# A change to a kernel

A Trainium2 kernel in raw Bass. Each change is traced through the code before it is run; then its result is given, and at the end why.

## The inputs

The reference program's inputs, by name, type and shape:

~~~text
x: float32 [2048, 256]
adj: float32 [2048, 2048]
L0_gnn_weight: float32 [256, 256]
L0_gnn_bias: float32 [256]
L0_gnn_node_w: float32 [256, 1]
L0_gnn_edge_w: float32 [256, 256]
L1_gnn_W_sa: float32 [256, 256]
L1_gnn_a_sa: float32 [1, 512]
L1_gnn_W_gcnb: float32 [256, 256]
L1_gnn_b_gcnb: float32 [256]
L1_gnn_Wa: float32 [1, 512]
L1_gnn_ba: float32 [1]
L1_gnn_Wb: float32 [1, 512]
L1_gnn_bb: float32 [1]
L2_gnn_weight: float32 [256, 256]
L3_gnn_W1: float32 [256, 512]
L3_gnn_b1: float32 [512]
L3_gnn_W2: float32 [512, 512]
L3_gnn_b2: float32 [512]
L3_gnn_W3: float32 [512, 256]
L3_gnn_b3: float32 [256]
~~~

## The kernel

This version passes the check below. Parts that the changes do not touch are left out, as marked.

~~~python
from contextlib import ExitStack
import numpy as np
import concourse.bass as bass
from concourse import mybir
F32 = mybir.dt.float32
F32R = mybir.dt.float32r
BF16 = mybir.dt.bfloat16
F16 = mybir.dt.float16
ALU = mybir.AluOpType
ACT = mybir.ActivationFunctionType
AX_X = mybir.AxisListType.X
RMAX = bass.bass_isa.ReduceOp.max
RADD = bass.bass_isa.ReduceOp.add
HI, LO = 0, 1
class Chain:
    def __init__(self, eng, sem):
        self.eng, self.sem, self.base, self.n = eng, sem, 0, 0
    def link(self, ins):
        ins.then_inc(self.sem, 1)
# ... lines 20 to 34 left out
def build(nc, x_in, adj_in, w0_in, b0_in, node_in, edge_in, wsa_in, asa_in, wg_in, bg_in,
          wa_in, ba_in, wb_in, bb_in, wl2_in, W1_in, b1_in, W2_in, b2_in, W3_in, b3_in, out):
    N, D = x_in.shape
    HID = W1_in.shape[1]
    P = 128
    T = N // P
    KD = D // P
    KH = HID // P
    CB = 512
    B = N // CB
    TB = CB // P
    HALF = N // 2
    BIG = 2.0 ** 53
    FAR = 1.0e38
    EPS = 1e-5
    SLOPE = 0.01
    XS = 2048.0
    TOP = 16384.0
# ... lines 53 to 58 stand in the diff
    AHEAD = 3
    STORED = T - TB
    ORDER = [t for k in range(TB) for t in (STORED + k, 3 * k, 3 * k + 1, 3 * k + 2)]
    ROW_BANK = (2, 3, 0, 1)
    P0 = [(what, b, f) for what, b in (("turn", 0), ("turn", 1), ("h", 0), ("turn", 2), ("h", 1), ("turn", 3), ("h", 2),
                                       ("h", 3)) for f in range(KD)]
# ... lines 65 to 71 stand in the diff
    TURN_BANK = (4, 5, 6, 6, 6, 7, 6, 6)
    AGG_EARLY = 8
    AGG_FIRST = (2, 2, 1, 1, 1, 1)
# ... lines 75 to 77 left out
    def banks_kept(t, last):
        return sum(len(kept_banks(r)) for r in range(t)) + sum(c <= last for c in kept_banks(t))
# ... lines 80 to 87 left out
                first_at[r, c] = at
        return first_at
    KEPT_FIRST = kept_places()
# ... lines 91 to 96 stand in the diff
        return v.rearrange("(a n) -> a n", a=1).to_broadcast([P, v.shape[0]])
    ctx = ExitStack()
    with ctx:
# ... lines 100 to 103 left out
        def sem(name):
            return ctx.enter_context(nc.semaphore(name))
        before = ExitStack()
# ... lines 107 to 110 left out
        before = ExitStack()
# ... lines 112 to 117 left out
        before = ExitStack()
        adjb = sb(before, "adjb", [P, AB, N], BF16)
        before.close()
        x16 = sb(ctx, "x16", [P, 2, T, D], F16)
        ident = sb(ctx, "ident", [P, P])
        identb = sb(ctx, "identb", [P, P], F16)
# ... lines 124 to 142 left out
        ROOM_B = KD * (2 * D + 6)
# ... lines 144 to 148 left out
        wgx = in_room(0, KD, D + 2)
        scr = in_room(KD * (D + 2), D)
        w16 = in_room(KD * (D + 2), KD * (D + 4)).bitcast(F16).rearrange("p (a k n) -> p a k n", a=2, k=KD)
        wsx = in_room(ROOM_B, KD, D + 4)
        arow = in_room(ROOM_B + KD * (D + 4), 2 * D)
        rowb = [in_room(first, N // 2).bitcast(BF16) for first in (ROOM_B, 0)]
# ... lines 155 to 162 left out
        fill = sb(lay0, "fill", [P, 2, N], BF16)
# ... lines 164 to 196 left out
        H = pair(lay1, "H", [P, T, D + 2])
# ... lines 198 to 231 left out
        ps = ctx.enter_context(nc.psum_tensor("ps", [P, 8, CB], F32))
        def bank(n, cols=CB):
            return ps[:, n, 0:cols]
        def agg_bank(layer, b, f):
            return 4 + f + (2 * (b % 2) if layer else 0)
        def bank16(n):
            return ps[:, n, :].bitcast(F16)
# ... lines 239 to 244 stand in the diff
            slot = t if t < STORED else t + AHEAD
            return G[:, slot, :].bitcast(F16)[:, part * HID + c0:part * HID + c0 + cols]
# ... lines 247 to 253 stand in the diff
        const_ready = sem("const_ready")
        w_ready = sem("w_ready")
# ... lines 256 to 262 left out
        adjT_landed = [sem(f"adjT_landed{k}") for k in range(AB)]
        row_landed, row_turned = ([sem(f"{name}{k}") for k in range(2)] for name in ("row_landed", "row_turned"))
        fill_ready, exp_done = sem("fill_ready"), sem("exp_done")
        p_hi, p_lo, sup_hi, sup_lo = sem("p_hi"), sem("p_lo"), sem("sup_hi"), sem("sup_lo")
        PT_landed = [sem(f"PT_landed{part}") for part in (HI, LO)]
        pv_mm, pv_read, xb_ready = sem("pv_mm"), sem("pv_read"), sem("xb_ready")
        y_normed = sem("y_normed")
# ... lines 270 to 274 left out
        conv_hi, conv_lo = sem("conv_hi"), sem("conv_lo")
# ... lines 276 to 298 left out
        def _(sp):
            x_tiles = x_in.rearrange("(t p) d -> p t d", p=P)
            sp.dma_start(x[:, 0:2, :], x_tiles[:, 0:2, :]).then_inc(x_first, 16)
            for c in range(B):
                tiles = slice(TB * c if c else 2, TB * c + TB)
                sp.dma_start(x[:, tiles, :], x_tiles[:, tiles, :]).then_inc(x_landed[c], 16)
                if c == 0:
                    sp.dma_start(we[:, :, :], w_tiles(edge_in)).then_inc(we_landed, 16)
# ... lines 307 to 319 stand in the diff
                sp.dma_start_transpose(adjT[:, 0, :, t * P:(t + 1) * P], adjb[:, t, :]).then_inc(adjT_landed[t], 16)
            def turn_later(t):
                k = ROW_AT[t]
                sp.wait_ge(row_landed[k], 16 * rows_at(k, t))
                sp.dma_start_transpose(adjT[:, t // TB, :, t % TB * P:(t % TB + 1) * P], rowb[k]) \
                    .then_inc(row_turned[k], 16)
            def turn_p(t, part):
                sp.wait_ge((p_hi, p_lo)[part], 2 * t + 2)
                wait_from(sp, pv_mm, t - 2)
                sp.dma_start_transpose(PT(part, t), (ph, pl)[part][:, :]).then_inc(PT_landed[part], 16)
            for t in range(AB):
# ... lines 331 to 334 left out
            sp.wait_ge(e_mm, B * T)
            for t in (TB, TB + 1):
                turn_later(t)
            sp.wait_ge(xb_ready, T)
            sp.dma_start(brow[:, :], vec_row(bg_in)).then_inc(bias1_landed, 16)
            for t in range(TB + 2, T):
                if t == 2 * TB:
                    sp.wait_ge(pv_mm, T)
                turn_later(t)
            for k in range(2):
                sp.wait_ge(row_turned[k], 16 * rows_at(k, T - 1))
            sp.dma_start(wlf[:, :, :], w_tiles(wl2_in)).then_inc(wt2_landed, 16)
            sp.wait_ge(l1_done, 4)
            sp.dma_start(W1f[:, :, :], w_tiles(W1_in)).then_inc(wh_landed, 16)
            sp.wait_ge(w_ready, 3)
            sp.dma_start(W2f[:, :, :], w_tiles(W2_in)).then_inc(wh_landed, 16)
            sp.dma_start(b1c[:, :], b1_in.rearrange("(k p) -> p k", p=P)).then_inc(wh_landed, 16)
            sp.dma_start(b2c[:, :], b2_in.rearrange("(k p) -> p k", p=P)).then_inc(wh_landed, 16)
            sp.dma_start(brow[:, :], vec_row(b3_in)).then_inc(wh_landed, 16)
            sp.wait_ge(h1_done, 4)
            sp.dma_start(W3f[:, :, :], w_tiles(W3_in)).then_inc(w3_landed, 16)
            with sp.Fori(0, T // 2) as i:
                for u in range(2):
                    sp.wait_ge(y_normed, 3 * T + 2 * i + u + 1)
                    sp.dma_start(out[bass.ds((2 * i + u) * P, P), :], ob[:, u, :]).then_inc(o_stored[u], 16)
            for u in range(2):
                sp.wait_ge(o_stored[u], 16 * (T // 2))
        @block.gpsimd
        def _(pool):
            own = Chain(pool, pool_own)
            for m in (ident, identb):
                own.link(nc.gpsimd.memset(m[:, :], 0.0))
                nc.gpsimd.affine_select(out=m[:, :], in_=m[:, :], compare_op=ALU.not_equal, fill=1.0, base=0,
# ... lines 368 to 380 left out
            def place_row0():
                pool.wait_ge(s_kept, banks_kept(1, -1))
                pool.wait_ge(p0_mm, P0_GROUPS)
                for c in range(1, B):
# ... lines 385 to 405 stand in the diff
                if t == TB:
                    pool.wait_ge(w16_ready, 1)
# ... lines 408 to 410 left out
                else:
                    pool.wait_ge(row_turned[k], 16 * (rows_at(k, t) - 1))
                nc.gpsimd.dma_start(rowb[k], adj_in[t * P:(t + 1) * P, :]).then_inc(row_landed[k], 16)
            def conv_high(t):
                pool.wait_ge(y_normed, t + 1)
                nc.gpsimd.tensor_scalar(x16[:, HI, t, :], x[:, t, :], XS, None, ALU.mult).then_inc(conv_hi, 1)
            for t in range(T):
# ... lines 418 to 424 stand in the diff
                if t >= T - 3:
                    conv_high(t)
# ... lines 427 to 430 left out
            def add_diagonal(b):
                pool.wait_ge(tm_ready, 2 * PAIRS * (b + 1))
                pool.wait_ge(agg_mm, KD * (b + 1))
                for k in range(TB):
                    nc.gpsimd.tensor_tensor(own_tile(b, k), own_tile(b, k), identb[:, :], ALU.add).then_inc(diag_added, 1)
            def take_diagonal(b):
                pool.wait_ge(agg_mm, KD * (B + b + 1))
                for k in range(TB):
                    nc.gpsimd.tensor_tensor(own_tile(b, k), own_tile(b, k), identb[:, :], ALU.subtract) \
                        .then_inc(diag_gone, 1)
            own.link(nc.gpsimd.tensor_scalar(dinv[:, :], deg[:, :], 1.0 / BIG, N + 1.0, ALU.mult, ALU.add))
# ... lines 442 to 484 left out
        def _(pe):
            mm = nc.tensor.matmul
            def project(to, s, cols, w, width, tiles=None):
                tiles = tiles or range(KD)
                for k in tiles:
                    for a, b in ((HI, HI), (HI, LO), (LO, HI)):
                        ins = mm(to, s[a][:, k, cols], w[b][:, k, 0:width],
# ... lines 492 to 495 left out
            def group0(n):
# ... lines 497 to 499 left out
                if n < P0_SUP:
                    what, b, f = P0[n]
                    if what == "turn":
                        for k in range(TB):
                            if k % 2 == 0:
                                pe.wait_ge(x_landed[b] if b or k else x_first, 16)
                            ins = nc.tensor.transpose(ps[:, to, k * P:(k + 1) * P],
                                                      x[:, b * TB + k, f * P:(f + 1) * P], ident[:, :])
                    else:
                        pe.wait_ge(we_ready, 1)
                        pe.wait_ge(p0_lo, P0.index(("turn", b, KD - 1)) + 1)
                        for k in range(KD):
                            for p, q in ((HI, HI), (HI, LO), (LO, HI)):
                                ins = mm(bank(to), wes[p][:, k, f * P:(f + 1) * P], xT0[q][:, k, b * CB:(b + 1) * CB],
                                         start=(k == 0 and (p, q) == (HI, HI)), stop=(k == KD - 1 and p == LO))
                else:
                    t = n - P0_SUP
                    pe.wait_ge(w_ready, 1)
                    ins = project(bank(to, D + 2), xT0, slice(t * P, (t + 1) * P), w0s, D + 2)
                ins.then_inc(p0_mm, 1)
# ... lines 520 to 522 left out
            def scores(t):
# ... lines 524 to 527 left out
                for c in range(B):
                    if t == 0:
                        pe.wait_ge(p0_lo, P0.index(("h", c, KD - 1)) + 1)
                    if c % 2 == 0:
                        wait_from(pe, e_read, 2 * (t - 1) + c // 2 + 1)
                    for m in range(TB * c, min(own, TB * c + TB)):
                        ins = nc.tensor.transpose(ps[:, c, (m - TB * c) * P:(m - TB * c + 1) * P],
                                                  kept[:, kept_at(m, t), :], ident[:, :])
                    first, last = max(own, TB * c), TB * c + TB
                    for k in range(KD) if first < last else ():
                        for p, q in ((HI, HI), (HI, LO), (LO, HI)):
                            ins = mm(ps[:, c, (first - TB * c) * P:CB],
                                     hT[p][:, k, t * P:(t + 1) * P], hT[q][:, k, first * P:last * P],
                                     start=(k == 0 and (p, q) == (HI, HI)), stop=(k == KD - 1 and p == LO))
                    ins.then_inc(e_mm, 1)
# ... lines 543 to 552 left out
            def weighted(t):
                u = t % 2
                wait_from(pe, pv_read, t - 1)
                for part in (HI, LO):
                    pe.wait_ge(PT_landed[part], 16 * (t + 1))
                for jt in range(T):
                    if t == 0 and jt % TB == 0:
                        pe.wait_ge(sup_lo, jt // TB + 1)
                    for part, c0 in ((HI, 0), (HI, D), (LO, 0)):
                        ins = mm(bank(6 + u, D), PT(part, t)[:, jt, :], sup[:, jt, c0:c0 + D],
                                 start=(jt == 0 and (part, c0) == (HI, 0)), stop=(jt == T - 1 and part == LO))
                ins.then_inc(pv_mm, 1)
            for n in range(P0_SUP):
                group0(n)
            scores(0)
            for n in range(P0_SUP, P0_GROUPS):
# ... lines 569 to 575 stand in the diff
                    weighted(SUMMED[t])
            def turn16(g):
                to = TURN_BANK[g]
# ... lines 579 to 586 left out
                    pe.wait_ge(t16_read, max(n for n in range(g) if TURN_BANK[n] == to) + 1)
                for i in range(2):
                    for part in (HI, LO):
                        for k in range(KD):
                            q = (2 * i + part) * KD + k
                            ins = nc.tensor.transpose(bank16(to)[:, q * P:(q + 1) * P],
                                                      x16[:, part, 2 * g + i, k * P:(k + 1) * P], identb[:, :])
                ins.then_inc(t16_mm, 1)
            def project16(g):
                if g == 0:
                    pe.wait_ge(w16_ready, 1)
                    pe.wait_ge(e_read, 2 * T)
                if g >= 2:
                    pe.wait_ge(p1_hi, 2 * g - 2)
                    pe.wait_ge(p1_lo, 2 * g - 2)
                    pe.wait_ge(ex_made, g - 1)
                pe.wait_ge(t16_read, g + 1)
                for t in (2 * g, 2 * g + 1):
                    for k in range(KD):
                        for p, q in ((HI, HI), (HI, LO), (LO, HI)):
                            ins = mm(bank(t % 4, D + 4), turned16(t, p, k), w16[:, q, k, :],
                                     start=(k == 0 and (p, q) == (HI, HI)), stop=(k == KD - 1 and p == LO))
                ins.then_inc(p1_mm, 1)
            def left_row(b):
# ... lines 611 to 617 left out
                for k in range(TB):
                    ins = nc.tensor.transpose(ps[:, 6 if b == 2 else 7, k * P:(k + 1) * P],
                                              ex[:, b * TB + k, 1:2].to_broadcast([P, P]), ident[:, :])
                ins.then_inc(sl_mm, 1)
            def aggregate_tiles(layer, b, f, jts):
                for jt in jts:
                    if jt == 0:
                        n = layer * B + b
                        if n == B + 1:
                            pe.wait_ge(g_ev, B * TB)
                        else:
                            wait_from(pe, agg_lo, (n - 1 if n <= B else n - 2) * KD + f + 1)
                    if f == 0 and isinstance(b, int) and b == 0:
                        pe.wait_ge(conv_lo, layer * T + jt + 1)
                    for part in (HI, LO):
                        ins = mm(bank(agg_bank(layer, b, f)), x16[:, part, jt, f * P:(f + 1) * P],
                                 adj(b, jt), start=(jt == 0 and part == HI),
                                 stop=(jt == T - 1 and part == LO))
                    if jt == T - 1:
                        ins.then_inc(agg_mm, 1)
            def aggregate(layer, b, f):
                aggregate_tiles(layer, b, f, range(T))
            def agg_early(*jts):
                for jt in jts:
                    if jt == 0:
                        pe.wait_ge(t16_read, 2)
                        for k in range(AB):
                            pe.wait_ge(adjT_landed[k], 16)
                    for f in range(KD):
                        aggregate_tiles(0, 0, f, (jt,))
# ... lines 648 to 655 stand in the diff
                turn16(g + 1)
                if g > 1:
                    project16(g)
# ... lines 659 to 661 left out
            project16(TURNS - 1)
            agg_early(TURNS - 2, TURNS - 1)
            left_row(1)
            def attend(b, pair):
                pe.wait_ge(es_lo, b * PAIRS + pair + 1)
                for jt in (2 * pair, 2 * pair + 1):
                    for k in range(TB):
                        if jt == 0 and b:
                            pe.wait_ge(z_ready, (b - 1) * TB + k + 1)
                        for p, q in ((HI, HI), (HI, LO), (LO, HI)):
                            ins = mm(bank(k, D + 2), es[p][:, (b * T + jt) % RE, k * P:(k + 1) * P], H[q][:, jt, :],
                                     start=(jt == 0 and (p, q) == (HI, HI)), stop=(jt == T - 1 and p == LO))
                ins.then_inc(e_used, 1)
            def neighbours(b):
                pe.wait_ge(agg_lo, (b + 1) * KD)
                for k in range(TB):
                    project(bank(G_BANK[k], D + 2), agg, slice(k * P, (k + 1) * P), wgs, D + 2).then_inc(g_mm, 1)
# ... lines 679 to 703 left out
            def out2(b):
                pe.wait_ge(w_ready, 3)
                for k in range(TB):
# ... lines 707 to 709 left out
                    project(bank(k, D), agg, slice(k * P, (k + 1) * P), wls, D).then_inc(o2_mm, 1)
# ... lines 711 to 721 left out
            def hidden1(b):
                pe.wait_ge(agg_lo, (2 * B + b + 1) * KD)
                for o in range(KH):
                    pe.wait_ge(h_f, 2 + b * KH + o - 1)
                    for k in range(KD):
                        for p, q in ((HI, HI), (HI, LO), (LO, HI)):
                            ins = mm(bank(o % 2), W1s[p][:, k, o * P:(o + 1) * P], agg[q][:, k, :],
                                     start=(k == 0 and (p, q) == (HI, HI)), stop=(k == KD - 1 and p == LO))
                    ins.then_inc(h_mm, 1)
            def rows(b, ws, width, last=False, uncounted=0, tiles=range(TB)):
                for k in tiles:
# ... lines 733 to 738 left out
                    for o in range(KH):
                        if k == 0:
                            pe.wait_ge(h_lo, 2 + b * KH + o + 1)
                        for p, q in ((HI, HI), (HI, LO), (LO, HI)):
                            ins = mm(bank(to, width), hh[p][:, o, k * P:(k + 1) * P], ws[q][:, o, :],
                                     start=(o == 0 and (p, q) == (HI, HI)), stop=(o == KH - 1 and p == LO))
                    ins.then_inc(r_mm, 1)
# ... lines 746 to 760 left out
            def hidden2(b, o):
                pe.wait_ge(h_f, 2 + (B + b - 1) * KH + o + 1)
                for jt in range(T):
                    for part in (HI, LO):
                        ins = mm(bank(4 + o), g16(jt, part, o * P, P), adj(b, jt),
                                 start=(jt == 0 and part == HI), stop=(jt == T - 1 and part == LO))
                ins.then_inc(h_mm, 1)
            for i, jt in enumerate(ORDER):
                pe.wait_ge(c3_lo, i + 1)
                for o in range(KH):
                    for part in (HI, LO):
                        ins = mm(bank(4 + o), g16(jt, part, o * P, P), adj(0, jt),
                                 start=(i == 0 and part == HI), stop=(i == T - 1 and part == LO))
                    if i == T - 1:
                        ins.then_inc(h_mm, 1)
# ... lines 776 to 781 left out
            for o in range(KH):
                pe.wait_ge(h_lo, 2 + (2 * B - 1) * KH + o + 1)
                for k in range(TB):
                    if o == 0 and k < 2:
                        pe.wait_ge(r_copied, 2 + (2 * B - 1) * TB + k - 1 - TB)
                    for p, q in ((HI, HI), (HI, LO), (LO, HI)):
                        ins = mm(bank(ROW_BANK[k], D), hh[p][:, o, k * P:(k + 1) * P], W3s[q][:, o, :],
                                 start=(o == 0 and (p, q) == (HI, HI)), stop=(o == KH - 1 and p == LO))
                    if o == KH - 1:
                        ins.then_inc(r_mm, 1)
            pe.drain().then_inc(h2_done, 1)
            for i, jt in enumerate(ORDER):
                pe.wait_ge(c3_lo, T + i + 1)
                for k in range(TB):
                    for part in (HI, LO):
                        ins = mm(bank(4 + k, D), adjT[:, 0, jt, k * P:(k + 1) * P], f16[:, jt, part * D:part * D + D],
                                 start=(i == 0 and part == HI), stop=(i == T - 1 and part == LO))
                    if i == T - 1:
                        ins.then_inc(o3_mm, 1)
            def out3(b, k):
                if not isinstance(b, int):
                    pe.wait_ge(o3_read, TB * b + k - TB + 1)
                for jt in range(T):
                    for part in (HI, LO):
                        ins = mm(bank(k, D), adjT[:, bass.ds(b, 1), jt, k * P:(k + 1) * P].rearrange("p a c -> p (a c)"),
                                 f16[:, jt, part * D:part * D + D], start=(jt == 0 and part == HI),
                                 stop=(jt == T - 1 and part == LO))
                ins.then_inc(o3_mm, 1)
# ... lines 810 to 815 left out
        def _(act):
# ... lines 817 to 819 left out
            run = nc.scalar.activation
            def group0(n):
                act.wait_ge(p0_mm, n + 1)
                if n < P0_SUP:
                    what, b, f = P0[n]
                    to = (xT0 if what == "turn" else hT)[HI][:, f, b * CB:(b + 1) * CB]
                    run(to, bank(4 + n % 4), ACT.Copy).then_inc(p0_hi, 1)
# ... lines 827 to 836 stand in the diff
                    first = max(TB * c, t + 1)
                    act.wait_ge(e_mm, B * t + c + 1)
                    at = kept_at(t, first)
                    to = kept[:, at:at + TB * c + TB - first, :].rearrange("p a b -> p (a b)")
                    run(to if t else em[:, 1, c * CB:c * CB + CB], ps[:, c, (first - TB * c) * P:CB], ACT.Copy) \
                        .then_inc(s_kept, 1)
            def exp_row(t):
                act.wait_ge(e_maxed, t + 1)
                run(em[:, t % 2, :], em[:, t % 2, :], ACT.Exp, bias=negm[:, t:t + 1], accum_out=Z[:, t:t + 1]) \
                    .then_inc(exp_done, 1)
            def p_high(t):
                wait_from(act, PT_landed[HI], 16 * t)
                act.wait_ge(exp_done, t + 1)
                for h in range(2):
                    cols = slice(h * HALF, (h + 1) * HALF)
                    if t:
                        act.wait_ge(p_lo, 2 * t - 1 + h)
                    run(ph[:, cols], em[:, t % 2, cols], ACT.Copy, scale=TOP).then_inc(p_hi, 1)
# ... lines 855 to 866 left out
            def support_high(c):
                part0 = slice(c * T // TB, (c + 1) * T // TB)
                run(sup[:, part0, 0:D], supf[:, part0, :], ACT.Copy, scale=g1[:, 2:3]).then_inc(sup_hi, 1)
# ... lines 870 to 875 left out
            run(nl[:, :], nl[:, :], ACT.Exp, bias=nst[:, 2:3], accum_out=nst[:, 3:4]).then_inc(node_exp, 1)
            for c in range(1, TB):
                support_high(c)
            def conv_high(tiles):
                for t in tiles:
                    if t == 0:
                        act.wait_ge(fill_ready, T - 2)
                    act.wait_ge(y_normed, t + 1)
                    run(x16[:, HI, t, :], x[:, t, :], ACT.Copy, scale=XS).then_inc(conv_hi, 1)
            make_fill(2)
            keep_row(2)
            exp_row(1)
            p_high(1)
            for t in range(2, T):
# ... lines 890 to 899 left out
            def turned_read(g):
# ... lines 901 to 904 left out
                run(xT16[:, g % KEPT, :], bank16(TURN_BANK[g]), ACT.Copy).then_inc(t16_read, 1)
            def projected(g):
                act.wait_ge(p1_mm, g + 1)
                two, at = slice(2 * g, 2 * g + 2), 2 * (g % 2)
                own.link(run(vj[:, two, :], ps[:, at:at + 2, D:D + 1], ACT.Exp, scale=gw[:, 4:5]))
                for i in range(2):
                    t = 2 * g + i
                    run(H[HI][:, t, 0:D], bank(at + i, D), ACT.Copy, scale=vj[:, t, :]).then_inc(p1_hi, 1)
            def column(first, last):
                run(H[HI][:, first:last, D:D + 1], vj[:, first:last, :], ACT.Copy).then_inc(H_ready, 1)
            def left_row(b):
                act.wait_ge(sl_mm, b + 1)
                run(slrow[:, b * CB:(b + 1) * CB], bank(6 if b == 2 else 7), ACT.Copy).then_inc(sl_read, 1)
            def agg_high(layer, b, f):
                act.wait_ge(agg_mm, (layer * B + b) * KD + f + 1)
                run(agg[HI][:, f, :], bank(agg_bank(layer, b, f)), ACT.Copy, scale=1.0 / XS).then_inc(agg_hi, 1)
            def edge_exp(b, pair):
# ... lines 922 to 924 left out
                own.link(run(es[HI][:, s, :], tm[:, s, :], ACT.Exp, scale=SLOPE - 1.0))
                run(tm[:, s, :], tm[:, s, :], ACT.Exp, scale=SLOPE - 1.0).then_inc(ef_ready, 1)
            def gates(b):
                act.wait_ge(g_ev, (b + 1) * TB)
                run(gate[:, :, :], gate[:, :, :], ACT.Tanh, scale=0.5).then_inc(gate_tanh, 1)
            def gated(b):
                act.wait_ge(gate_ready, b + 1)
                for k in range(TB):
                    run(g4[:, k, :], g4[:, k, :], ACT.Copy, scale=gate[:, k, 1:2]).then_inc(gated_ready, 1)
            def sigmoid(b, k):
                m = b * TB + k
                act.wait_ge(z_ready, m + 1)
                own.link(run(z[:, k, :], z[:, k, :], ACT.Tanh, scale=0.5))
                act.wait_ge(y_normed, T + m - 1)
                run(y[:, k % 2, :], z[:, k, :], ACT.Copy, scale=0.5, bias=0.5).then_inc(sig_ready, 1)
            def conv_high(layer, t, scale):
                act.wait_ge(y_normed, layer * T + t + 1)
                run(x16[:, HI, t, :], x[:, t, :], ACT.Copy, scale=scale).then_inc(conv_hi, 1)
            def block1(b):
                for pair in range(DEEP, PAIRS):
                    if b and pair - DEEP < TB:
                        sigmoid(b - 1, pair - DEEP)
                    edge_exp(b, pair)
# ... lines 948 to 959 left out
                    edge_exp(b + 1, 1)
                    edge_exp(b + 1, 2)
            turned_read(0)
            turned_read(1)
            act.wait_ge(y_normed, T - 3)
            run(x16[:, HI, T - 4, :], x[:, T - 4, :], ACT.Copy, scale=XS).then_inc(conv_hi, 1)
            projected(0)
            projected(1)
            for g in range(1, TURNS - 1):
                turned_read(g + 1)
                if g > 1:
# ... lines 971 to 981 left out
            run(wi[:, :], ex[:, :, 1], ACT.Exp, scale=SLOPE).then_inc(w_exp, 1)
# ... lines 983 to 995 left out
            def relu2(b, tiles=range(TB)):
                for k in tiles:
# ... lines 998 to 1000 left out
                    run(xb[:, k % 2, :], bank(k, D), ACT.Relu, scale=dinv[:, bass.ds(n, 1)]).then_inc(relu_ready, 1)
# ... lines 1002 to 1015 left out
            for f, s in ((W1f[:, :, :], W1s), (W2f, W2s)):
                run(s[HI][:, :, :], f, ACT.Copy).then_inc(wp_hi, 1)
# ... lines 1018 to 1020 left out
            def hidden(b, o, frm, bias, scale):
# ... lines 1022 to 1025 left out
                run(hf[:, o % 2, :], bank(frm), ACT.Relu, bias=bias[:, o:o + 1], scale=scale).then_inc(h_f, 1)
            def rows(b, to, first, width, tiles=range(TB)):
                for k in tiles:
                    act.wait_ge(r_mm, b * TB + k + 1)
                    run(tile(to, b * TB + k + first), bank(2 + k % 2, width), ACT.Copy).then_inc(r_copied, 1)
# ... lines 1031 to 1044 left out
            for jt in ORDER:
# ... lines 1046 to 1048 left out
                else:
                    if jt >= AHEAD:
                        act.wait_ge(c3_lo, ORDER.index(jt - AHEAD) + 1)
                    frm = G[:, jt + AHEAD, :]
                run(g16(jt, HI), frm, ACT.Copy, scale=g1[:, 2:3]).then_inc(c3_hi, 1)
# ... lines 1054 to 1062 left out
            for jt in ORDER:
# ... lines 1064 to 1068 left out
                run(f16[:, jt, 0:D], frm, ACT.Copy, scale=g1[:, 2:3]).then_inc(c3_hi, 1)
            act.drain().then_inc(h2_done, 1)
        @block.vector
        def _(dve):
# ... lines 1073 to 1075 left out
            tt, stt, ts = nc.vector.tensor_tensor, nc.vector.scalar_tensor_tensor, nc.vector.tensor_scalar
# ... lines 1077 to 1081 left out
            def normed(m, u, to):
                dve.wait_ge(rstd_ready, m + 1)
                ts(to, y[:, u, :], mv[:, u, 0:1], rstd[:, u, 1:2], ALU.subtract, ALU.mult).then_inc(y_normed, 1)
# ... lines 1085 to 1093 left out
            for n, (what, b, f) in enumerate(P0):
                if n == P0_SUP - 2:
                    dve.wait_ge(w0_landed, 48)
# ... lines 1097 to 1100 left out
                parts, cols = (xT0 if what == "turn" else hT), slice(b * CB, (b + 1) * CB)
                low(parts[LO][:, f, cols], bank(4 + n % 4), parts[HI][:, f, cols]).then_inc(p0_lo, 1)
# ... lines 1103 to 1107 left out
            def masked_max(t, u, h):
# ... lines 1109 to 1112 left out
                cols = slice(h * HALF, (h + 1) * HALF)
# ... lines 1114 to 1116 left out
            def p_low(t, u):
                wait_from(dve, PT_landed[LO], 16 * t)
                for h in range(2):
                    dve.wait_ge(p_hi, 2 * t + h + 1)
                    cols = slice(h * HALF, (h + 1) * HALF)
                    stt(pl[:, cols], em[:, u, cols], TOP, ph[:, cols], ALU.mult, ALU.subtract).then_inc(p_lo, 1)
            def final0(t, u):
# ... lines 1124 to 1129 left out
                stt(y[:, u, :], bank(6 + u, D), rowf[:, u, 2:3], xb[:, u, :], ALU.mult, ALU.add).then_inc(pv_read, 1)
                dve.wait_ge(pv_read, t + 1)
                moments(u)
            def maxima(t, u):
                dve.wait_ge(fill_ready, t + 1)
# ... lines 1135 to 1139 left out
                ts(negm[:, t:t + 1], mx[:, u, 0:1], mx[:, u, 1:2], -1.0, ALU.max, ALU.mult).then_inc(e_maxed, 1)
            def weight_products():
                dve.wait_ge(wt1_landed, 7 * 16)
                for k in range(KD):
                    for g, c in ((0, D), (1, 0)):
                        own.link(nc.vector.tensor_tensor_reduce(
                            out=scr, in0=wsx[:, k, 0:D], in1=arow[:, c:c + D], scale=1.0, scalar=0.0,
                            op0=ALU.mult, op1=ALU.add, accum_out=wsx[:, k, D + g:D + g + 1]))
                nc.vector.tensor_reduce(gw[:, 0:1], wsx.rearrange("p a b -> p (a b)"), AX_X, ALU.max,
                                        apply_absolute_value=True).then_inc(wsmax_ready, 1)
            def weight_parts():
                dve.wait_ge(wsmax_all, 1)
                own.link(nc.vector.reduce_max(gw[:, 1:2], bank(4, P), AX_X))
                own.link(ts(gw[:, 3:4], gw[:, 1:2], 1e-30, 1.0 / TOP, ALU.max, ALU.mult))
                own.link(nc.vector.reciprocal(gw[:, 2:3], gw[:, 3:4]))
                own.link(ts(gw[:, 3:4], gw[:, 3:4], 1.0 / XS, None, ALU.mult))
                own.link(ts(gw[:, 4:5], gw[:, 3:4], -SLOPE, None, ALU.mult))
                own.link(ts(w16[:, HI, :, :], wsx, gw[:, 2:3], None, ALU.mult))
                stt(w16[:, LO, :, :], wsx, gw[:, 2:3], w16[:, HI, :, :], ALU.mult, ALU.subtract) \
                    .then_inc(w16_ready, 1)
            def conv_first(tiles):
                for t in tiles:
                    if t == 0:
                        dve.wait_ge(fill_ready, T)
                    dve.wait_ge(conv_hi, t + 1)
                    stt(x16[:, LO, t, :], x[:, t, :], XS, x16[:, HI, t, :], ALU.mult, ALU.subtract) \
                        .then_inc(conv_lo, 1)
            def projected(g):
                two, at = slice(2 * g, 2 * g + 2), 2 * (g % 2)
                dve.wait_ge(p1_hi, 2 * g + 2)
                ts(ex[:, two, :], ps[:, at:at + 2, D:D + 4], gw[:, 3:4], None, ALU.mult).then_inc(ex_made, 1)
                for i in range(2):
                    t = 2 * g + i
                    stt(H[LO][:, t, 0:D], bank(at + i, D), vj[:, t, :], H[HI][:, t, 0:D].bitcast(F32),
                        ALU.mult, ALU.subtract).then_inc(p1_lo, 1)
# ... lines 1175 to 1198 left out
            own.link(nc.vector.reduce_max(nst[:, 1:2], bank(4, P), AX_X))
            ts(nst[:, 2:3], nst[:, 1:2], -1.0, None, ALU.mult).then_inc(node_neg, 1)
            def support_low(c):
                part0 = slice(c * T // TB, (c + 1) * T // TB)
                dve.wait_ge(sup_hi, c + 1)
                stt(sup[:, part0, D:2 * D], supf[:, part0, :], g1[:, 2:3], sup[:, part0, 0:D], ALU.mult, ALU.subtract) \
# ... lines 1205 to 1209 left out
            own.link(nc.vector.reduce_sum(nst[:, 4:5], ps[:, 4, P:2 * P], AX_X))
            own.link(nc.vector.reciprocal(nst[:, 3:4], nst[:, 4:5]))
            own.link(ts(nst[:, 3:4], nst[:, 3:4], g1[:, 3:4], 1.0 / TOP, ALU.mult, ALU.mult))
# ... lines 1213 to 1221 stand in the diff
            p_low(T - 3, 1)
            dve.wait_ge(p_lo, 2 * T - 4)
# ... lines 1224 to 1235 left out
            for part in (HI, LO):
                own.link(nc.vector.memset(H[part][:, :, D + 1:D + 2].bitcast(F32), 0.0))
# ... lines 1238 to 1249 left out
            def gate_parts():
                split(wgx, wgs)
# ... lines 1252 to 1256 left out
                ts(dsc[:, :], dinv[:, :], XS, None, ALU.mult).then_inc(dsc_ready, 1)
                dve.wait_ge(w_exp, 1)
                own.link(ts(wi[:, :], wi[:, :], EPS, None, ALU.mult))
            def agg_low(layer, b, f):
                dve.wait_ge(agg_hi, (layer * B + b) * KD + f + 1)
                stt(agg[LO][:, f, :], bank(agg_bank(layer, b, f)), 1.0 / XS, agg[HI][:, f, :].bitcast(F32),
                    ALU.mult, ALU.subtract).then_inc(agg_lo, 1)
# ... lines 1264 to 1286 left out
            def make_gates(b):
                dve.wait_ge(gate_tanh, b + 1)
                ts(gate[:, :, :], gate[:, :, :], 0.5, 0.5, ALU.mult, ALU.add).then_inc(gate_ready, 1)
# ... lines 1290 to 1311 left out
            def block1(b):
# ... lines 1313 to 1332 left out
                if not last:
                    edge_scores(b + 1, 1)
                    edge_low(b + 1, 1)
                    edge_scores(b + 1, 2)
            def conv_low(layer, t, scale):
                dve.wait_ge(conv_hi, layer * T + t + 1)
                stt(x16[:, LO, t, :], x[:, t, :], scale, x16[:, HI, t, :], ALU.mult, ALU.subtract) \
                    .then_inc(conv_lo, 1)
            for k in range(AB):
                dve.wait_ge(adjT_landed[k], 16)
            dve.wait_ge(ex_made, 6)
            dve.wait_ge(sl_read, 1)
            edge_scores(0, 0)
# ... lines 1346 to 1424 left out
            for i, jt in enumerate(ORDER):
                dve.wait_ge(c3_hi, i + 1)
                frm = bank(ROW_BANK[jt - STORED], HID) if jt >= STORED else G[:, jt + AHEAD, :]
                stt(g16(jt, LO), frm, g1[:, 2:3], g16(jt, HI), ALU.mult, ALU.subtract).then_inc(c3_lo, 1)
# ... lines 1429 to 1478 left out
~~~

## The check

Each version is built for the chip and then run in the instruction-level simulator with its race detector on. The run must end, and the outputs must be finite and agree with the reference within bounds. A version can fail by a data race, a semaphore race, a deadlock, NaN or inf, wrong values, a read of memory that it has not written, or a refusal by the build. The simulator fills memory that was never written with NaN and refuses most reads of bytes that still belong to an earlier tile.

## Change 1, to the kernel above

~~~diff
--- before.py
+++ after.py
@@ -53,6 +53,8 @@
     RE = 6
     DEEP = RE // 2
     AB = 4
+    ROOMED = (4, 5)
+    PRODUCTS, BOUND, SPLIT = 6, 8, 9
     PAIRS = T // 2
     G_BANK = (6, 7, 4, 5)
     AGG_TILES = (4, 3, 3, 2, 2, 2)
@@ -65,7 +67,7 @@
     P0_SUP = len(P0)
     P0_GROUPS = P0_SUP + T
     TURNS, GROUP, KEPT = T // 2, 4 * KD * P, 3
-    LATER_LOADED = {9: 4}
+    LATER_LOADED = {10: 4}
     PLACES = 75
     SUMMED = {t: t - 2 if t < TB - 1 else t - 3 for t in range(2, T) if t != TB - 1}
     HIGH_ROUND = {T - 4: range(0, 2), T - 3: range(2, 6), T - 2: range(6, 10)}
@@ -91,6 +93,10 @@
     assert [KEPT_FIRST[0, c] for c in range(1, B)] == [TB * c - TB for c in range(1, B)]
     def kept_at(t, c):
         return KEPT_FIRST[t, c // TB] + c - max(c // TB * TB, t + 1)
+    def adj_slot(t):
+        return t if t < AB else AB + ROOMED.index(t) if t in ROOMED else (t - 2) % AB
+    def adj_signals(t):
+        return 16 * sum(adj_slot(r) == adj_slot(t) for r in range(t + 1))
     def w_tiles(w):
         return w.rearrange("(k p) n -> p k n", p=P)
     def vec_row(v):
@@ -239,6 +245,8 @@
         def turned16(t, part, k):
             q = (t % 2 * 2 + part) * KD + k
             return xT16[:, t // 2 % KEPT, q * P:(q + 1) * P]
+        def adj_row(t):
+            return rowb[ROOMED.index(t)] if t in ROOMED else adjb[:, adj_slot(t), :]
         def adj(b, jt):
             return adjT[:, bass.ds(b, 1), jt, :].rearrange("p a c -> p (a c)")
         def g16(t, part, c0=0, cols=HID):
@@ -247,7 +255,7 @@
         f16 = x16[:, :, :, :].rearrange("p a t d -> p (a t d)").rearrange("p (t c) -> p t c", t=T)
         x_first, x_landed = sem("x_first"), [sem(f"x_landed{c}") for c in range(B)]
         we_landed, we_ready = sem("we_landed"), sem("we_ready")
-        w0_landed, adj_landed = sem("w0_landed"), [sem(f"adj_landed{k}") for k in range(AB)]
+        w0_landed, adj_landed = sem("w0_landed"), [sem(f"adj_landed{k}") for k in range(AB + len(ROOMED))]
         bias1_landed = sem("bias1_landed")
         wt1_landed, wt2_landed = sem("wt1_landed"), sem("wt2_landed")
         wh_landed, w3_landed = sem("wh_landed"), sem("w3_landed")
@@ -307,13 +315,7 @@
             sp.dma_start(w0x[:, :, 0:D], w_tiles(w0_in)).then_inc(w0_landed, 16)
             sp.dma_start(w0x[:, :, D:D + 1], w_tiles(node_in)).then_inc(w0_landed, 16)
             sp.dma_start(brow[:, :], vec_row(b0_in)).then_inc(w0_landed, 16)
-            sp.dma_start(wsx[:, :, 0:D], w_tiles(wsa_in)).then_inc(wt1_landed, 16)
-            sp.dma_start(arow, asa_in.to_broadcast([P, 2 * D])).then_inc(wt1_landed, 16)
-            sp.dma_start(wgx[:, :, 0:D], w_tiles(wg_in)).then_inc(wt1_landed, 16)
-            for g, (w, b) in enumerate(((wa_in, ba_in), (wb_in, bb_in))):
-                cols = w.rearrange("a (s k p) -> p s k a", s=2, p=P)
-                sp.dma_start(wgx[:, :, D + g:D + g + 1], cols[:, 0, :, :]).then_inc(wt1_landed, 16)
-                sp.dma_start(wsx[:, :, D + 2 + g:D + 3 + g], cols[:, 1, :, :]).then_inc(wt1_landed, 16)
+            for g, b in enumerate((ba_in, bb_in)):
                 sp.dma_start(bab[:, 0, g:g + 1], vec_row(b)).then_inc(bias1_landed, 16)
             def turn_adj(t):
                 sp.wait_ge(adj_landed[t], 16)
@@ -385,21 +387,33 @@
                     nc.gpsimd.tensor_copy(kept[:, TB * c - TB:TB * c, :].rearrange("p a b -> p (a b)"),
                                           em[:, 1, c * CB:c * CB + CB]).then_inc(row0_placed, 1)
             def load_adj(t):
-                if t >= AB:
-                    if t < AB + TB:
-                        pool.wait_ge(adjT_landed[t % AB], 16)
-                    pool.wait_ge(fill_ready, t - AB + 1)
-                nc.gpsimd.dma_start(adjb[:, t % AB, :], adj_in[t * P:(t + 1) * P, :]).then_inc(adj_landed[t % AB], 16)
+                slot = adj_slot(t)
+                if t > ROOMED[-1]:
+                    if t < 2 * AB + 2:
+                        pool.wait_ge(adjT_landed[slot], 16)
+                        pool.wait_ge(fill_ready, t - AB - 1)
+                    else:
+                        pool.wait_ge(fill_ready, t - AB + 1)
+                nc.gpsimd.dma_start(adj_row(t), adj_in[t * P:(t + 1) * P, :]).then_inc(adj_landed[slot], 16)
+            def load_weights():
+                pool.wait_ge(fill_ready, ROOMED[-1] + 1)
+                nc.gpsimd.dma_start(wsx[:, :, 0:D], w_tiles(wsa_in)).then_inc(wt1_landed, 16)
+                nc.gpsimd.dma_start(arow, asa_in.to_broadcast([P, 2 * D])).then_inc(wt1_landed, 16)
+                nc.gpsimd.dma_start(wgx[:, :, 0:D], w_tiles(wg_in)).then_inc(wt1_landed, 16)
+                for g, w in enumerate((wa_in, wb_in)):
+                    cols = w.rearrange("a (s k p) -> p s k a", s=2, p=P)
+                    nc.gpsimd.dma_start(wgx[:, :, D + g:D + g + 1], cols[:, 0, :, :]).then_inc(wt1_landed, 16)
+                    nc.gpsimd.dma_start(wsx[:, :, D + 2 + g:D + 3 + g], cols[:, 1, :, :]).then_inc(wt1_landed, 16)
             pool.wait_ge(x_first, 16)
             for c in range(B):
                 pool.wait_ge(x_landed[c], 16)
             pool.wait_ge(w0_landed, 48)
-            for t in range(AB + 1):
+            for t in range(ROOMED[-1] + 2):
                 load_adj(t)
             bias_x(0, 0, pv_read)
             bias_x(1, 1, pv_read)
             place_row0()
-            for t in range(AB + 1, 2 * AB):
+            for t in range(ROOMED[-1] + 2, 2 * AB + 2):
                 load_adj(t)
             def load_later(t):
                 k = ROW_AT[t]
@@ -418,7 +432,9 @@
                 norm_factor(t, t % 2)
                 if t + 2 < T:
                     bias_x(t + 2, t % 2, pv_read)
-                if t + 2 * AB < T:
+                if t == 1:
+                    load_weights()
+                if 2 <= t < T - 2 * AB:
                     load_adj(t + 2 * AB)
                 if t in LATER_LOADED:
                     load_later(LATER_LOADED[t])
@@ -569,7 +585,7 @@
                 group0(n)
             for t in range(1, T):
                 scores(t)
-                if t == 6:
+                if t == BOUND:
                     pe.wait_ge(wsmax_ready, 1)
                     nc.tensor.transpose(bank(4, P), gw[:, 0:1].to_broadcast([P, P]), ident[:, :]).then_inc(wsmax_all, 1)
                 if t in SUMMED:
@@ -648,8 +664,8 @@
             weighted(T - 3)
             turn16(0)
             turn16(1)
+            project16(0)
             weighted(T - 2)
-            project16(0)
             project16(1)
             weighted(T - 1)
             for g in range(1, TURNS - 1):
@@ -827,10 +843,10 @@
                 else:
                     run(supf[:, n - P0_SUP, :], bank(4 + n % 4, D), ACT.Copy).then_inc(p0_hi, 1)
             def make_fill(t):
-                act.wait_ge(adj_landed[t % AB], 16 * (t // AB + 1))
+                act.wait_ge(adj_landed[adj_slot(t)], adj_signals(t))
                 if t >= 2:
                     act.wait_ge(e_read, 2 * (t - 1))
-                run(fill[:, t % 2, :], adjb[:, t % AB, :], ACT.Copy, scale=BIG, bias=-BIG,
+                run(fill[:, t % 2, :], adj_row(t), ACT.Copy, scale=BIG, bias=-BIG,
                     accum_out=deg[:, t:t + 1]).then_inc(fill_ready, 1)
             def keep_row(t, banks=range(B)):
                 for c in (c for c in kept_banks(t) if c in banks):
@@ -1213,9 +1229,9 @@
             own.link(ts(nl[:, :], nl[:, :], nst[:, 3:4], None, ALU.mult))
             for t in range(2, T - 2):
                 round0(t)
-                if t == 4:
+                if t == PRODUCTS:
                     weight_products()
-                if t == 7:
+                if t == SPLIT:
                     weight_parts()
             maxima(T - 2, 0)
             normed(T - 6, 0, x[:, T - 6, :])
~~~

### Trace

1. Hunks in order.
- Constants: `ROOMED = (4, 5)`, `PRODUCTS, BOUND, SPLIT = 6, 8, 9`; `LATER_LOADED` moves from 9 to 10.
- `adj_slot`, `adj_signals`, `adj_row`: map adjacency rows to `adjb` slots or `rowb`.
- `adj_landed`: four semaphores become six.
- SP: seven weight loads on `wt1_landed` leave; the two `bab` loads stay.
- Pool: `load_adj` waits, new `load_weights`, loop ranges 7 and 7..9, main-loop loads 10..15.
- PE: bound transpose into bank 4 moves from t=6 to t=8; `project16(0)` goes ahead of `weighted(T - 2)`.
- ACT: `make_fill` uses the new slot, count and source.
- DVE: products after round 6 (was 4), split after round 9 (was 7).

2. Sizes. `HIGH_ROUND`, `ORDER` and `STORED` fit T=16, TB=4, N=2048. `GROUP = 4 * KD * P` f16 in one 2 KiB bank fits KD=2, D=256. `adjb` is [P,4,2048] BF16: 4096 bytes per slot, 16384 in all.

3. Slots by hand: rows 0..3 go to 0..3; 4 and 5 to `rowb[0]` and `rowb[1]`; 6..9 to 0..3; 10..13 to 0..3; 14 to slot 0; 15 to slot 1. Formerly row t sat in t%4, so rows 12..15 ended in slots 0..3. `adj_signals` gives 32 for row 6, 48 for row 10, 64 for row 14, 16 for rows 4 and 5. These agree with the DMAs per semaphore.

4. Is a slot reloaded while its old row is needed? Row 6 waits `adjT_landed[0]` and fill_ready 6-4-1=1, so row 0 is filled and transposed. Row 9 waits 4, row 3 filled. Row 10 waits 7, row 6 filled; row 15 waits 12, row 11 filled. Reuse within `adjb` is closed by the `adjT_landed` waits for rows 6 to 9 together with `pool.wait_ge(fill_ready, ...)`.

5. Room. With ROOM_B=2*518=1036 words, `rowb[0]` covers 1036..2060 and `rowb[1]` covers 0..1024. `wsx` is 1036..1556, `arow` 1556..2068, `wgx` 0..516, `scr` and `w16` from 516. Could the weights land on rows 4 or 5? `load_weights` first waits fill_ready 6, and only the fills read those rows now: `turn_adj` covers rows below 4, and `turn_later` has its own reload. ACT waited on both landings before filling, so the DMA writes are ordered too. The first products wait 7*16 on `wt1_landed`: 1+1+1+2*2 loads give exactly 7. Closed.

6. Legality of the moved DMAs: they target SBUF from DRAM with the access patterns SP used, with no transpose. The Trainium skill's DMA page lets GpSimd issue ordinary DMAs. The one-word columns need about 256 elements each, so descriptor counts are small. Closed.

7. Does the new Pool order hang? At t=1 `load_weights` waits fill_ready 6, the value the removed `load_adj(9)` waited for in that iteration. At t=0 the wait for 5 disappears. Iteration 2 waits 7 as before. The pre-loop loads wait 1, then 2, 3, 4, the former values. Products after round 6 need only Pool iteration 1. The printed waits close without a cycle.

8. PE and DVE. The bound after `scores(8)` needs DVE past round 6; the split after round 9 needs that bound. Both distances equal the old ones (4 to 6 and 6 to 7). Bank 4 has no printed user but the split between that transpose and `turn16(0)`, which follows `weighted(13)`; that needs `p_low(13)`, issued on DVE after the split. `load_later(4)` at Pool t=10 still waits `w16_ready`. Closed.

9. `project16(0)` early: it waits `w16_ready`, `e_read` 32 and `t16_read` 1 while `weighted(14)` is unissued. Does the last score round need `weighted(14)`? SP's `turn_p(15)` waits on `pv_mm` from 13, supplied by earlier sums; `p_high(15)` needs `PT_landed[HI]` 240, the transpose of tile 14, and `p_low(14)`. Neither asks for `weighted(14)`. DVE's order around `maxima(15)` is in omitted lines 1224 to 1235, so this stays open but shows no cycle.

10. What else lies on `adjb`? The allocation reads `adjb = sb(before, "adjb", [P, AB, N], BF16)`, `before.close()`, then `x16 = sb(ctx, "x16", [P, 2, T, D], F16)`. `adjb` is released just before `x16` is placed, and `x16` is 2*16*256*2 = 16384 bytes, the same size. HI tiles 0..7 occupy slot 0, HI 8..15 slot 1, LO 0..7 slot 2, LO 8..15 slot 3.

11. Which waits guard the overlay? On ACT, `conv_high(tiles)` has `if t == 0: act.wait_ge(fill_ready, T - 2)`, 14 fills, rows 0..13. On DVE, `conv_first` waits `fill_ready` T. In the old map rows 12 and 13 were the last in slots 0 and 1, so 14 fills freed the HI half, while rows 14 and 15 lay under LO, guarded by 16. In the new map rows 14 and 15 lie in slots 0 and 1, under HI. The wait of 14 does not cover them, and the hunk list does not touch it.

12. Could ACT's own order still protect row 14? `HIGH_ROUND` gives tiles 0 and 1 to round T-4=12, tiles 2..5 to round 13, tiles 6..9 to round 14. ACT issues `make_fill(2)` before its loop from t=2, consistent with `make_fill(t + 1)` inside and with a threshold of 14 at round 12. The loop body, lines 890 to 899, is omitted, but the printed guard accepts exactly rows 0..13. Under it `conv_high(0)` writes bytes 0..511 of slot 0 before row 14 is filled.

13. Is the row-14 DMA at least complete by then? Pool issues `load_adj(14)` at t=6 after fill_ready 11. Its completion is known through `adj_landed[0]` reaching 64, which ACT first waits for in `make_fill(14)`. `conv_high(0)` waits only `fill_ready` and `y_normed`. The DMA write and the ACT write to the same slot-0 bytes are therefore unordered. The Trainium skill's DMA page makes the full completion semaphore the ordering guarantee; issuing earlier is not enough.

14. Consequence if the DMA lands first: ACT overwrites up to the first 512 BF16 entries of row 14, and `make_fill(14)` reads f16 features as mask bits, giving wrong degrees and mask. Tiles 8 and 9 threaten row 15 in slot 1 likewise. The unordered writes are met first.

15. Weighing: room reuse, counts and moved weights close, and the PE swap shows no cycle. The overlay with a stale threshold is a concrete conflict. The forecast is a data race between the row-14 load into `adjb` slot 0 and ACT's first HI writes of `x16`, with corrupted adjacency behind it. The omitted ACT loop body leaves only a small remaining doubt.

Verdict before the run: it fails with a data race (chance of passing: 6 in 100).

### Result

The version failed with a data race.

~~~text
RaceCondition: Single-core race (core 0)
WRITE(x16) without proper synchronization with prior op WRITE(adjb) that updates adj_landed0 to 64, but this WRITE only waited on adj_landed0 >= 48. The prior op is SDMA packets on SWDGE queue 0 (qPoolDynamic) engines 0,1,2,3,4,5,6,7,8,9,10,11,12,13,14,15 (#21 on engine 0).
Prior Instruction I-343 :  PL DMACopy wait:S[fill_ready]>=11 out=[dt.bfloat16@adjb_set:[[8192, 128], [1, 2048]]] in=[dt.float32@in_adj_set+3670016:[[2048, 128], [1, 2048]]] queue=qPoolDynamic mode=Copy oob_is_err=True cce_op=AluOpType.bypass single_packet=False ant_dge_precooked=False  update:S[adj_landed0]+=16
Current Instruction I-6221 : ACT Activation wait:S[y_normed]>=1 out=[dt.float16@x16_set:[[8192, 128], [1, 256]]] in=[dt.float32@x_set:[[4096, 128], [1, 256]], 0, 2048, 0] func=ActivationFunctionType.Copy  update:S[conv_hi]++1
~~~

## Trying a fix

Steps 10 to 13 already found this: I-343 is the row-14 load (fourth load on `adj_landed0`, 64; `fill_ready` 11), and I-6221 is ACT's `conv_high(0)` on slot 0. ACT had waited only for 48, row 10. Rows 12 and 13 must again end in slots 0 and 1, and 14 and 15 in 2 and 3.

~~~diff
--- before.py
+++ after.py
@@ -95,5 +95,5 @@
         return KEPT_FIRST[t, c // TB] + c - max(c // TB * TB, t + 1)
     def adj_slot(t):
-        return t if t < AB else AB + ROOMED.index(t) if t in ROOMED else (t - 2) % AB
+        return (t + 2) % AB if t < AB else AB + ROOMED.index(t) if t in ROOMED else t % AB
     def adj_signals(t):
         return 16 * sum(adj_slot(r) == adj_slot(t) for r in range(t + 1))
@@ -319,6 +319,6 @@
                 sp.dma_start(bab[:, 0, g:g + 1], vec_row(b)).then_inc(bias1_landed, 16)
             def turn_adj(t):
-                sp.wait_ge(adj_landed[t], 16)
-                sp.dma_start_transpose(adjT[:, 0, :, t * P:(t + 1) * P], adjb[:, t, :]).then_inc(adjT_landed[t], 16)
+                sp.wait_ge(adj_landed[adj_slot(t)], 16)
+                sp.dma_start_transpose(adjT[:, 0, :, t * P:(t + 1) * P], adj_row(t)).then_inc(adjT_landed[t], 16)
             def turn_later(t):
                 k = ROW_AT[t]
@@ -391,5 +391,5 @@
                 if t > ROOMED[-1]:
                     if t < 2 * AB + 2:
-                        pool.wait_ge(adjT_landed[slot], 16)
+                        pool.wait_ge(adjT_landed[t - ROOMED[-1] - 1], 16)
                         pool.wait_ge(fill_ready, t - AB - 1)
                     else:
~~~

Rows 0 to 3 start in slots 2, 3, 0, 1. Rows 6 to 9 still replace rows 0 to 3, and rows 10 to 15 replace 6 to 11, so every fill count and Pool wait value stays. Rows 12 and 13 end under the HI half, which 14 fills free. Counts follow `adj_signals`. The risk is a left-out line that names `adjb` or `adj_landed` by row, or a fault in the room reuse or the `project16(0)` move that the first race hid. Chance of passing: 80 in 100.

The patched version passed the check.

The pass confirms that the new slot map cures the race: rows 14 and 15 now lie under LO, behind the wait for 16 fills. It adds no wait and gives up no part of the change. The try's "must again end" is too strong, since rows 14 and 15 could also trade places. No left-out line proved to need the old slots. The patched version was not run on a chip.

## Why change 1 failed

The deciding rule is that a wait on a count of fills frees bytes only if the last row in them is among those fills. The Trainium skill's DMA page adds that only the full semaphore count shows landed data. Before the change, t % 4 kept both last rows under LO. A chip would be harmed: either row 14 or the `x16` data is overwritten (not run).

The trace in hindsight. The forecast was right. Steps 11 to 13 decided it, and they hold. Step 12 rests on the left-out loop body of ACT, and so does the extent of damage in step 14, the "first 512 BF16 entries" and row 15; the message names row 14 alone. Step 14's claim about row 15 does not follow from step 12: if each round issues `make_fill(t + 1)` before its writes to `x16`, as the threshold of 14 at round 12 requires there, then round 14 fills row 15 before it writes tiles 8 and 9. Step 14's wrong values are absent from the patched version. Its pass also settles, in the simulator, the open doubt of step 9 about `project16(0)` ahead of `weighted(T - 2)`, and bears out the room reuse of step 5 and the Pool waits of step 7, whose values the patch leaves as they were.

To carry over. When a change remaps which rows occupy the slots of a buffer, recompute for every tensor later laid over it which row is last in the bytes under each part, and check that the wait before the first overwrite covers that row's landing and its last reader.
